# A change to a kernel

A Trainium2 kernel in raw Bass. Each change is traced through the code before it is run; then its result is given, and at the end why.

## The inputs

The reference program's inputs, by name, type and shape:

~~~text
dense_ctx: float32 [1024, 16]
ids: int32 [1024, 32]
tbl_0: float32 [12500, 32]
tbl_1: float32 [1000, 32]
tbl_2: float32 [1250, 32]
tbl_3: float32 [125000, 32]
tbl_4: float32 [1250, 32]
tbl_5: float32 [125000, 32]
tbl_6: float32 [1000, 32]
tbl_7: float32 [12500, 32]
tbl_8: float32 [125000, 32]
tbl_9: float32 [1250, 32]
tbl_10: float32 [12500, 32]
tbl_11: float32 [1250, 32]
tbl_12: float32 [1000, 32]
tbl_13: float32 [1250, 32]
tbl_14: float32 [1000, 32]
tbl_15: float32 [125000, 32]
tbl_16: float32 [1250, 32]
tbl_17: float32 [1250, 32]
tbl_18: float32 [1250, 32]
tbl_19: float32 [12500, 32]
tbl_20: float32 [1000, 32]
tbl_21: float32 [1000, 32]
tbl_22: float32 [1250, 32]
tbl_23: float32 [1000, 32]
tbl_24: float32 [1250, 32]
tbl_25: float32 [1000, 32]
tbl_26: float32 [125000, 32]
tbl_27: float32 [1250, 32]
tbl_28: float32 [125000, 32]
tbl_29: float32 [12500, 32]
tbl_30: float32 [1250, 32]
tbl_31: float32 [12500, 32]
W_top1: float32 [272, 512]
b_top1: float32 [512]
W_top2: float32 [512, 256]
b_top2: float32 [256]
W_top3: float32 [256, 1]
L0_rec_filter_0: float32 [1, 1024, 128]
L0_rec_filter_1: float32 [1, 4096, 128]
~~~

## The kernel

This version passes the check below. Lines that stand in the diff are not repeated here, as marked.

~~~python
import concourse.bass as bass
from concourse import mybir
from contextlib import ExitStack
F32 = mybir.dt.float32
F32R = mybir.dt.float32r
U32 = mybir.dt.uint32
ALU = mybir.AluOpType
ACT = mybir.ActivationFunctionType
AX = mybir.AxisListType
P = 128
BATCH, FIELDS, DIM = 1024, 32, 32
TILES = BATCH // P
N1, N2 = 128, 128
DENSE = 16
HID1, HID2 = 512, 256
STEPS = 4
GROUPS = TILES * DIM // STEPS
GROUPS_PER_TILE = DIM // STEPS
# ... lines 19 to 35 stand in the diff
def flat(g):
    return g[0] * 2 + g[1]
def is_first(g):
    return isinstance(g[0], int) and flat(g) == 0
def tile_of(group, most=TILES - 1):
    tile = group >> 3
# ... lines 42 to 47 stand in the diff
        def sb(name, shape, dt=F32):
            return ctx.enter_context(nc.sbuf_tensor(name, shape, dt))
        def pb(name):
            return ctx.enter_context(nc.psum_tensor(name, [P, 512], F32))
        def sem(name):
            return ctx.enter_context(nc.semaphore(name))
        ids_sb = sb("ids_sb", [P, TILES, FIELDS], mybir.dt.int32)
        index = sb("index", [P, 2, FIELDS], mybir.dt.int32)
        emb = sb("emb", [P, 2, FIELDS, DIM])
        emb_d = emb[:, :, :, :].rearrange("p t f d -> p t d f")
# ... lines 58 to 63 stand in the diff
        w0_sum = sb("w0_sum", [P, CHUNKS, N1])
        w0_hi = sb("w0_hi", [P, CHUNKS, N1], F32R)
        w0_lo = sb("w0_lo", [P, CHUNKS, N1], F32R)
        w1_hi = sb("w1_hi", [P, FIELDS * N2], F32R)
# ... lines 68 to 80 stand in the diff
        wt3 = sb("wt3", [P, HID2 // P])
        bt1 = sb("bt1", [P, HID1 // P])
# ... lines 83 to 92 stand in the diff
        gv_ps = [pb(f"gv_ps{i}") for i in range(RING_V)]
        tail_ps = [zt_ps, c_ps, *gs_ps, *gv_ps]
        ids_in = sem("ids_in")
        w0_in = sem("w0_in")
        w1_in = sem("w1_in")
        mlp_in = sem("mlp_in")
        out_done = sem("out_done")
        ident_ready = sem("ident_ready")
        index_ready = sem("index_ready")
        gathered = sem("gathered")
        w0_zeroed = sem("w0_zeroed")
        w0_summed = sem("w0_summed")
        w0_hi_ready = sem("w0_hi_ready")
        w0_ready = sem("w0_ready")
        w1_hi_ready = sem("w1_hi_ready")
        w1_ready = sem("w1_ready")
        xe_ready = sem("xe_ready")
        xs_ready = sem("xs_ready")
        z_ready = sem("z_ready")
        zt_ready = sem("zt_ready")
        z_hi_ready = sem("z_hi_ready")
        z_lo_ready = sem("z_lo_ready")
        chunk_done = sem("chunk_done")
        p_hi_ready = sem("p_hi_ready")
        p_lo_ready = sem("p_lo_ready")
        sum1_done = sem("sum1_done")
        gs_ready = sem("gs_ready")
# ... lines 120 to 130 stand in the diff
        h1_ready = sem("h1_ready")
        m2_done = sem("m2_done")
        h2_ready = sem("h2_ready")
        m3_done = sem("m3_done")
        y_ready = sem("y_ready")
        PAIRS_LOOPED = GROUPS // 2 - 1
        block = ctx.enter_context(nc.Block())
# ... lines 138 to 152 stand in the diff
            sp.dma_start(wt1[:, 0:2, :], w_top1[0:2 * P, :].rearrange("(a p) n -> p a n", p=P)).then_inc(mlp_in, 16)
            sp.dma_start(wt1[0:DENSE, 2, :], w_top1[2 * P:2 * P + DENSE, :]).then_inc(mlp_in, 16)
            sp.dma_start(wt2[:, :, :], w_top2.rearrange("(a p) n -> p a n", p=P)).then_inc(mlp_in, 16)
            sp.dma_start(wt3[:, :], w_top3).then_inc(mlp_in, 16)
            sp.dma_start(bt1[:, :], b_top1).then_inc(mlp_in, 16)
            sp.dma_start(bt2[:, :], b_top2).then_inc(mlp_in, 16)
            sp.wait_ge(y_ready, 2)
            sp.dma_start(out.rearrange("b n -> n b"), y_sb[:, :]).then_inc(out_done, 16)
            sp.wait_ge(out_done, 16)
        MLP_IN = 7 * 16
        @block.gpsimd
        def _(pool):
            def take_index(tile, buf, after):
                if after is not None:
                    pool.wait_ge(gathered, after)
                pool.tensor_copy(index[:, buf, :], ids_sb[:, bass.ds(tile, 1), :].rearrange("p a f -> p (a f)"))\
                    .then_inc(index_ready, 1)
            def gather(field, buf):
                pool.indirect_dma_start(
# ... lines 172 to 193 stand in the diff
                    for gt in range(GROUPS_PER_TILE):
                        if more and gt == 0:
                            tile = pair * 2 + odd
# ... lines 197 to 209 stand in the diff
            for field in range(FIELDS):
                gather(field, 0)
            pool.memset(ident[:, :], 0.0).then_inc(ident_ready, 1)
# ... lines 213 to 229 stand in the diff
                act.wait_ge(gathered, tile_of(flat(g)) * (FIELDS * 16) + FIELDS * 16)
            def copy_xe(g):
                tile, d = tile_of(flat(g)), (flat(g) & (GROUPS_PER_TILE - 1)) * STEPS
                src = emb_d[:, bass.ds(tile & 1, 1), bass.ds(d, STEPS), :].rearrange("p a d f -> p (a d) f")
                act.activation(xe[:, :, 0:FIELDS], src, ACT.Copy).then_inc(xe_ready, 1)
                act.activation(xe[:, :, FIELDS:XE], src[:, :, 0:XE - FIELDS], ACT.Copy).then_inc(xe_ready, 1)
            def copy_xs(g, buf):
                tile, d = tile_of(flat(g)), (flat(g) & (GROUPS_PER_TILE - 1)) * STEPS
# ... lines 238 to 259 stand in the diff
                nxt, par = later(g, 1), g[1]
                act.wait_ge(xs_ready, count(1, g, 0))
                for s in range(SLOTS):
                    if prepare and s == XE_SLOT:
                        act.wait_ge(z_ready, count(1, nxt, 0))
# ... lines 265 to 278 stand in the diff
                        copy_xs(nxt, 1 - par)
            act.wait_ge(w0_summed, 1)
            act.activation(w0_hi[:, :, :], w0_sum[:, :, :], ACT.Copy).then_inc(w0_hi_ready, 1)
            act.wait_ge(w1_in, 16)
            act.activation(w1_hi[:, :], w1_sb, ACT.Copy).then_inc(w1_hi_ready, 1)
            zero = (0, 0)
            wait_xe(zero)
            copy_xe(zero)
            copy_xs(zero, 0)
            act.wait_ge(z_ready, 1)
            copy_xe((0, 1))
            for k in range(CHUNKS):
                high(zero, k, k % 2)
            relu_high(zero, 0)
            act.wait_ge(w1_ready, 1)
            with act.Fori(0, PAIRS_LOOPED) as pair:
                for par in range(2):
                    period((pair, par), True, True)
            period((PAIRS_LOOPED, 0), True, False)
            period((PAIRS_LOOPED, 1), False, False)
            act.wait_ge(t_ready, 4)
            for a in range(2):
                act.activation(h0[:, 1, a * 512:(a + 1) * 512], tail_ps[a][:, :], ACT.Copy).then_inc(h0_ready, 1)
                act.activation(h0[0:DENSE, 2, a * 512:(a + 1) * 512], tail_ps[2 + a][0:DENSE, :], ACT.Copy)\
                    .then_inc(h0_ready, 1)
            for o in range(HID1 // P):
                for a in range(2):
                    act.wait_ge(m1_done, o * 2 + a + 1)
                    act.activation(h1[:, o, a * 512:(a + 1) * 512], tail_ps[4 + (o * 2 + a) % 4][:, :], ACT.Relu,
                                   bias=bt1[:, o:o + 1]).then_inc(h1_ready, 1)
            for o in range(HID2 // P):
                for a in range(2):
                    act.wait_ge(m2_done, o * 2 + a + 1)
                    act.activation(h2[:, o, a * 512:(a + 1) * 512], tail_ps[o * 2 + a][:, :], ACT.Relu,
                                   bias=bt2[:, o:o + 1]).then_inc(h2_ready, 1)
            for a in range(2):
                act.wait_ge(m3_done, a + 1)
# ... lines 316 to 332 stand in the diff
                                         in1=p_hi[:, buf, :].bitcast(F32), op0=ALU.max, op1=ALU.subtract)\
                    .then_inc(p_lo_ready, 1)
                if not (is_first(g)):
                    dve.wait_ge(sum1_done, count(1, g, -1))
# ... lines 337 to 375 stand in the diff
                            if s == LO_SLOT[k]:
# ... lines 377 to 430 stand in the diff
        @block.tensor
        def _(pe):
            def transpose_chunk(g, k):
                if k == 0:
# ... lines 435 to 459 stand in the diff
                pe.matmul(to, hi, w_lo, start=False, stop=False)
                pe.matmul(to, lo, w_hi, start=False, stop=True).then_inc(ready, 1)
            def period(g, layer1):
                nxt, par = later(g, 1), g[1]
                pe.wait_ge(p_lo_ready, count(1, g, 0))
                for s in range(SLOTS):
                    if layer1:
                        for k in range(CHUNKS):
                            if s == M_SLOT[k]:
                                multiply_chunk(nxt, k, ((1 - par) * CHUNKS + k) % 2)
                            if s == T_SLOT[k]:
                                transpose_chunk(nxt, k)
                    g_bank(g, s)
            pe.wait_ge(ident_ready, 2)
            for k in range(CHUNKS):
                transpose_chunk((0, 0), k)
                if k == 0:
                    pe.wait_ge(w0_ready, 1)
                multiply_chunk((0, 0), k, k % 2)
            pe.wait_ge(w1_ready, 1)
            with pe.Fori(0, PAIRS_LOOPED) as pair:
                for par in range(2):
# ... lines 482 to 493 stand in the diff
                                        ident[:, :])
                last.then_inc(t_ready, 1)
            pe.wait_ge(h0_ready, 5)
            for o in range(HID1 // P):
                for a in range(2):
                    i = o * 2 + a
                    if i >= 4:
                        pe.wait_ge(h1_ready, i - 3)
                    cols = slice(a * 512, (a + 1) * 512)
                    to = tail_ps[4 + i % 4][:, :]
                    pe.matmul(to, wt1[:, 0, o * P:(o + 1) * P], h0[:, 0, cols], start=True, stop=False)
                    pe.matmul(to, wt1[:, 1, o * P:(o + 1) * P], h0[:, 1, cols], start=False, stop=False)
                    pe.matmul(to, wt1[0:DENSE, 2, o * P:(o + 1) * P], h0[0:DENSE, 2, cols], start=False, stop=True)\
                        .then_inc(m1_done, 1)
            pe.wait_ge(h1_ready, 8)
            for o in range(HID2 // P):
                for a in range(2):
                    for k in range(HID1 // P):
                        last = pe.matmul(tail_ps[o * 2 + a][:, :], wt2[:, k, o * P:(o + 1) * P],
                                         h1[:, k, a * 512:(a + 1) * 512], start=(k == 0), stop=(k == HID1 // P - 1))
                    last.then_inc(m2_done, 1)
            pe.wait_ge(h2_ready, 4)
            for a in range(2):
                for k in range(HID2 // P):
                    last = pe.matmul(tail_ps[4 + a][0:1, :], wt3[:, k:k + 1], h2[:, k, a * 512:(a + 1) * 512],
                                     start=(k == 0), stop=(k == HID2 // P - 1))
                last.then_inc(m3_done, 1)
def kernel(**inputs):
    import numpy as np
    import concourse.bacc as bacc
    from concourse.bass_utils import run_bass_kernel_spmd
    nc = bacc.Bacc("TRN2", target_bir_lowering=False, num_devices=1)
    arrays = {}
    def dram(name, a):
        a = np.ascontiguousarray(a)
        arrays[name] = a
        return nc.dram_tensor(name, a.shape, mybir.dt.from_np(a.dtype), kind="ExternalInput").ap()
    w0 = np.asarray(inputs["L0_rec_filter_0"])[0]
    pairs = [(h, (h + k) % FIELDS) for k in range(OFFSETS) for h in range(FIELDS)][:PAIRS]
    ids = dram("ids", inputs["ids"])
    dense = dram("dense_ctx", inputs["dense_ctx"])
    tables = [dram(f"tbl_{f}", inputs[f"tbl_{f}"]) for f in range(FIELDS)]
    w_top1, w_top2 = dram("W_top1", inputs["W_top1"]), dram("W_top2", inputs["W_top2"])
    b_top1, b_top2, w_top3 = (
        dram(n, np.asarray(inputs[n]).reshape(-1, P).T) for n in ("b_top1", "b_top2", "W_top3"))
    w0_a = dram("w0_a", w0[np.array([h * FIELDS + m for h, m in pairs])])
    w0_b = dram("w0_b", w0[np.array([m * FIELDS + h for h, m in pairs])])
    w1 = dram("w1", np.asarray(inputs["L0_rec_filter_1"])[0])
    out = nc.dram_tensor("y", (BATCH, 1), F32, kind="ExternalOutput").ap()
    dlrm_tower(nc, ids, dense, tables, w_top1, b_top1, w_top2, b_top2, w_top3, w0_a, w0_b, w1, out)
    r = run_bass_kernel_spmd(nc, [arrays], core_ids=[0])
    return r.results[0]["y"]
~~~

## The check

Each version is built for the chip and then run in the instruction-level simulator with its race detector on. The run must end, and the outputs must be finite and agree with the reference within bounds. A version can fail by a data race, a semaphore race, a deadlock, NaN or inf, wrong values, a read of memory that it has not written, or a refusal by the build. The simulator fills memory that was never written with NaN and refuses most reads of bytes that still belong to an earlier tile.

## Change 1, to the kernel above

~~~diff
--- before.py
+++ after.py
@@ -19,17 +19,22 @@
 COLS = STEPS * P
 OFFSETS = FIELDS // 2 + 1
 PAIRS = FIELDS * (FIELDS // 2) + FIELDS // 2
-CHUNKS = -(-PAIRS // P)
-ZCOLS = CHUNKS * P
+FULL = FIELDS * (FIELDS // 2) // P
+CHUNKS = FULL + 1
+ORDER = [0, 1, 2, 4, 3]
+ZCOLS = FULL * P
 XE = FIELDS + FIELDS // 2
 BANKS = FIELDS * N2 // 512
 HPB = 512 // N2
 SLOTS = STEPS * BANKS
-HALF = SLOTS // 2
-HSTEP = BANKS // 2
+PATTERN = ["SVSSVSVS", "VSVSVSVS"] * (STEPS // 2)
+OWNER = "".join(PATTERN)
+S_BANKS, V_BANKS = OWNER.count("S"), OWNER.count("V")
+S_MOST = max(p.count("S") for p in PATTERN)
 RING_S, RING_V = 2, 4
 V_AHEAD = RING_V * HPB
-GATHERS_BY = [6, 6, 6, 6, 6, 2, 0, 0]
+TREE = [p.count("S") - 2 for p in PATTERN]
+GATHERS_BY = [5, 5, 5, 6, 6, 5, 0, 0]
 def count(per_group, g, event):
     pair, odd = g
     return pair * (2 * per_group) + (odd * per_group + event + 1)
@@ -42,6 +47,8 @@
     return tile if isinstance(tile, int) else tile.with_bounds(min_val=0, max_val=most)
 def later(g, n):
     return (g[0], g[1] + n)
+def own(s):
+    return OWNER[:s].count(OWNER[s]), OWNER[s - s % BANKS:s].count(OWNER[s])
 def dlrm_tower(nc, ids, dense, tables, w_top1, b_top1, w_top2, b_top2, w_top3, w0_a, w0_b, w1, out):
     ctx = ExitStack()
     with ctx:
@@ -58,6 +65,7 @@
         xe = sb("xe", [P, STEPS, XE])
         xs = sb("xs", [P, 2, STEPS, FIELDS])
         z = sb("z", [P, STEPS, ZCOLS])
+        z_far = sb("z_far", [P, STEPS * FIELDS])
         z_hi = sb("z_hi", [P, 2, COLS], F32R)
         z_lo = sb("z_lo", [P, 2, COLS], F32R)
         w0_sb = sb("w0_sb", [P, 2, CHUNKS, N1])
@@ -68,13 +76,13 @@
         w1_lo = sb("w1_lo", [P, FIELDS * N2], F32R)
         p_hi = sb("p_hi", [P, 2, COLS], F32R)
         p_lo = sb("p_lo", [P, 2, COLS], F32R)
-        scaled = sb("scaled", [P, 2, HSTEP * 512])
-        part_s = sb("part_s", [P, 2, N2])
-        part_v = sb("part_v", [P, 2, N2])
-        both_v = sb("both_v", [P, N2])
-        cur2 = sb("cur2", [P, N2])
+        scaled = sb("scaled", [P, 2, S_MOST * 512])
+        part_s = sb("part_s", [P, 2, STEPS, 2, N2])
+        part_v = sb("part_v", [P, 2, STEPS, 2, N2])
+        parts = sb("parts", [P, STEPS, 2, N2])
+        cur2 = sb("cur2", [P, STEPS, N2])
         sum1 = sb("sum1", [P, TILES, COLS])
-        sum2 = sb("sum2", [P, TILES + 1, N2])
+        sum2 = sb("sum2", [P, TILES + 1, STEPS * N2])
         ident = sb("ident", [P, P])
         wt1 = sb("wt1", [P, 3, HID1])
         wt2 = sb("wt2", [P, HID1 // P, HID2])
@@ -83,10 +91,12 @@
         bt2 = sb("bt2", [P, HID2 // P])
         dense_sb = sb("dense_sb", [P, TILES, DENSE])
         h0 = sb("h0", [P, 3, BATCH])
-        h1 = sb("h1", [P, HID1 // P, BATCH])
-        h2 = sb("h2", [P, HID2 // P, BATCH])
         y_sb = sb("y_sb", [1, BATCH])
-        w1_sb = scaled[:, :, :].rearrange("p a n -> p (a n)")
+        z2 = sb("z2", [P, TILES, N2])
+        flat_scaled = scaled[:, :, :].rearrange("p a n -> p (a n)")
+        w1_sb = flat_scaled[:, 0:FIELDS * N2]
+        h1 = flat_scaled[:, 0:HID1 // P * BATCH].rearrange("p (o b) -> p o b", b=BATCH)
+        h2 = z[:, :, :].rearrange("p c k -> p (c k)").rearrange("p (o b) -> p o b", b=BATCH)
         zt_ps = pb("zt_ps")
         c_ps = pb("c_ps")
         gs_ps = [pb(f"gs_ps{i}") for i in range(RING_S)]
@@ -120,11 +130,12 @@
         gv_ready = sem("gv_ready")
         gs_free = sem("gs_free")
         added = sem("added")
-        both_ready = sem("both_ready")
-        part_s_ready = sem("part_s_ready")
         tree = sem("tree")
+        folded = sem("folded")
+        parts_ready = sem("parts_ready")
         cur2_ready = sem("cur2_ready")
         sum2_done = sem("sum2_done")
+        z2_ready = sem("z2_ready")
         t_ready = sem("t_ready")
         h0_ready = sem("h0_ready")
         m1_done = sem("m1_done")
@@ -138,15 +149,16 @@
         @block.sync
         def _(sp):
             sp.dma_start(ids_sb[:, :, :], ids.rearrange("(t p) f -> p t f", p=P)).then_inc(ids_in, 16)
-            full = (CHUNKS - 1) * P
             sp.wait_ge(w0_zeroed, 1)
-            sp.dma_start(w0_sb[:, 0, 0:CHUNKS - 1, :],
-                         w0_a[0:full, :].rearrange("(c p) n -> p c n", p=P)).then_inc(w0_in, 16)
-            sp.dma_start(w0_sb[0:PAIRS - full, 0, CHUNKS - 1, :], w0_a[full:PAIRS, :]).then_inc(w0_in, 16)
+            sp.dma_start(w0_sb[:, 0, 0:FULL, :],
+                         w0_a[0:ZCOLS, :].rearrange("(c p) n -> p c n", p=P)).then_inc(w0_in, 16)
             sp.dma_start(w0_sb[FIELDS:P, 1, 0, :], w0_b[FIELDS:P, :]).then_inc(w0_in, 16)
-            sp.dma_start(w0_sb[:, 1, 1:CHUNKS - 1, :],
-                         w0_b[P:full, :].rearrange("(c p) n -> p c n", p=P)).then_inc(w0_in, 16)
-            sp.dma_start(w0_sb[0:PAIRS - full, 1, CHUNKS - 1, :], w0_b[full:PAIRS, :]).then_inc(w0_in, 16)
+            sp.dma_start(w0_sb[:, 1, 1:FULL, :],
+                         w0_b[P:ZCOLS, :].rearrange("(c p) n -> p c n", p=P)).then_inc(w0_in, 16)
+            for c in range(STEPS):
+                rows = slice(c * FIELDS, c * FIELDS + PAIRS - ZCOLS)
+                sp.dma_start(w0_sb[rows, 0, FULL, :], w0_a[ZCOLS:PAIRS, :]).then_inc(w0_in, 16)
+                sp.dma_start(w0_sb[rows, 1, FULL, :], w0_b[ZCOLS:PAIRS, :]).then_inc(w0_in, 16)
             sp.dma_start(w1_sb.rearrange("p (h n) -> p h n", n=N2),
                          w1.rearrange("(h m) n -> m h n", m=N1)).then_inc(w1_in, 16)
             sp.dma_start(dense_sb[:, :, :], dense.rearrange("(t p) k -> p t k", p=P)).then_inc(mlp_in, 16)
@@ -172,22 +184,25 @@
                     out=emb[:, buf, field, :], out_offset=None, in_=tables[field],
                     in_offset=bass.IndirectOffsetOnAxis(ap=index[:, buf, field:field + 1].bitcast(U32), axis=0),
                 ).then_inc(gathered, 16)
-            def add_up(pair, step):
-                n = pair * (2 * GROUPS_PER_TILE * STEPS) + step
-                buf = step % 2
-                pool.wait_ge(gs_free, n * HSTEP + HSTEP + RING_S)
-                pool.tensor_tensor(scaled[:, buf, 0:1024], scaled[:, buf, 0:1024], scaled[:, buf, 1024:2048],
-                                   ALU.add).then_inc(tree, 1)
-                pool.wait_ge(tree, n * 3 + 1)
-                pool.tensor_tensor(scaled[:, buf, 0:512], scaled[:, buf, 0:512], scaled[:, buf, 512:1024],
-                                   ALU.add).then_inc(tree, 1)
-                pool.wait_ge(tree, n * 3 + 2)
-                pool.tensor_tensor(scaled[:, buf, 0:256], scaled[:, buf, 0:256], scaled[:, buf, 256:512],
-                                   ALU.add).then_inc(tree, 1)
-                pool.wait_ge(tree, n * 3 + 3)
-                pool.wait_ge(cur2_ready, n + 1)
-                pool.tensor_tensor(part_s[:, buf, :], scaled[:, buf, 0:128], scaled[:, buf, 128:256],
-                                   ALU.add).then_inc(part_s_ready, 1)
+            def add_up(pair, group, c):
+                g = pair * (2 * GROUPS_PER_TILE) + group
+                buf, banks = scaled[:, c % 2, :], PATTERN[c].count("S")
+                here = g * S_BANKS + RING_S + sum(p.count("S") for p in PATTERN[:c])
+                done = g * sum(TREE) + sum(TREE[:c])
+                pool.wait_ge(gs_free, here + 4)
+                pool.tensor_tensor(buf[:, 0:1024], buf[:, 0:1024], buf[:, 1024:2048], ALU.add).then_inc(tree, 1)
+                pool.wait_ge(tree, done + 1)
+                pool.tensor_tensor(buf[:, 0:512], buf[:, 0:512], buf[:, 512:1024], ALU.add).then_inc(tree, 1)
+                for b in range(4, banks):
+                    pool.wait_ge(gs_free, here + b + 1)
+                    pool.wait_ge(tree, done + b - 2)
+                    pool.tensor_tensor(buf[:, 0:512], buf[:, 0:512], buf[:, b * 512:(b + 1) * 512],
+                                       ALU.add).then_inc(tree, 1)
+                if c == 0:
+                    pool.wait_ge(parts_ready, g + 1)
+                pool.wait_ge(tree, done + banks - 2)
+                to = part_s[:, group % 2, c, :, :].rearrange("p a n -> p (a n)")
+                pool.tensor_tensor(to, buf[:, 0:256], buf[:, 256:512], ALU.add).then_inc(folded, 1)
             def two_tiles(pair, last):
                 for odd in range(2):
                     more = not (last and odd)
@@ -197,13 +212,13 @@
                             pool.wait_ge(xs_ready, tile * GROUPS_PER_TILE + 1)
                             take_index(tile + 1, 1 - odd, tile * (FIELDS * 16) + FIELDS * 16)
                             pool.wait_ge(index_ready, tile + 2)
-                        add_up(pair, (odd * GROUPS_PER_TILE + gt) * STEPS)
+                        add_up(pair, odd * GROUPS_PER_TILE + gt, 0)
                         if more:
                             at = sum(GATHERS_BY[:gt])
                             for field in range(at, at + GATHERS_BY[gt]):
                                 gather(field, 1 - odd)
                         for c in range(1, STEPS):
-                            add_up(pair, (odd * GROUPS_PER_TILE + gt) * STEPS + c)
+                            add_up(pair, odd * GROUPS_PER_TILE + gt, c)
             pool.wait_ge(ids_in, 16)
             take_index(0, 0, None)
             pool.wait_ge(index_ready, 1)
@@ -213,17 +228,18 @@
             pool.wait_ge(ident_ready, 1)
             pool.affine_select(out=ident[:, :], in_=ident[:, :], compare_op=ALU.not_equal, fill=1.0,
                                base=0, pattern=[[-1, P]], channel_multiplier=1).then_inc(ident_ready, 1)
-            pool.memset(part_s[:, :, :], 0.0).then_inc(part_s_ready, 2)
+            pool.memset(part_s[:, :, :, :, :], 0.0).then_inc(folded, 2)
             with pool.Fori(0, TILES // 2 - 1) as pair:
                 two_tiles(pair, False)
             two_tiles(TILES // 2 - 1, True)
-        T_SLOT = [1 + 5 * k for k in range(CHUNKS)]
+        T_SLOT = [0, 5, 10, 15, 19]
         HI_SLOT = T_SLOT
-        LO_SLOT = [2 + 5 * k for k in range(CHUNKS)]
-        M_SLOT = [5 + 5 * k for k in range(CHUNKS)]
-        P_HI_SLOT, P_LO_SLOT = 26, 27
-        XE_SLOT, XS_SLOT = 8, 16
-        Z_SLOT = [23, 25, 29, 31]
+        LO_SLOT = [t + 1 for t in T_SLOT]
+        M_SLOT = [5, 10, 15, 19, 23]
+        P_HI_SLOT, P_LO_SLOT = 24, 25
+        XE_SLOT, XS_SLOT = 17, 8
+        Z_SLOT = [28, 31]
+        JOIN_SLOT = [12, 13, 14]
         @block.scalar
         def _(act):
             def wait_xe(g):
@@ -238,22 +254,25 @@
                 src = emb_d[:, bass.ds(tile & 1, 1), bass.ds(d, STEPS), :].rearrange("p a d f -> p (a d) f")
                 act.activation(xs[:, buf, :, :], src, ACT.Copy).then_inc(xs_ready, 1)
             def high(g, k, buf):
+                cols = P if ORDER[k] == FULL else COLS
                 act.wait_ge(zt_ready, count(CHUNKS, g, k))
                 if not (is_first(g) and k < 2):
                     act.wait_ge(chunk_done, count(CHUNKS, g, k - 2))
-                act.activation(z_hi[:, buf, :], zt_ps[:, :], ACT.Copy).then_inc(z_hi_ready, 1)
+                act.activation(z_hi[:, buf, 0:cols], zt_ps[:, 0:cols], ACT.Copy).then_inc(z_hi_ready, 1)
             def relu_high(g, buf):
                 act.wait_ge(chunk_done, count(CHUNKS, g, CHUNKS - 1))
                 act.activation(p_hi[:, buf, :], c_ps[:, :], ACT.Relu).then_inc(p_hi_ready, 1)
-            def scale_bank(g, c, q):
-                i = c * HSTEP + q
-                act.wait_ge(gs_ready, count(HALF, g, i))
-                if q == 0:
-                    act.wait_ge(part_s_ready, count(STEPS, g, c))
+            def scale_bank(g, s):
+                c, q = s // BANKS, s % BANKS
+                i, at = own(s)
+                if at == 0:
+                    act.wait_ge(folded, count(STEPS, g, c))
+                act.wait_ge(gs_ready, count(S_BANKS, g, i))
+                bank = gs_ps[(g[1] % 2 * S_BANKS + i) % RING_S]
                 for j in range(HPB):
-                    h = 2 * q * HPB + j
-                    last = act.activation(scaled[:, c % 2, (q * HPB + j) * N2:(q * HPB + j + 1) * N2],
-                                          gs_ps[i % RING_S][:, j * N2:(j + 1) * N2], ACT.Copy,
+                    h = q * HPB + j
+                    last = act.activation(scaled[:, c % 2, (at * HPB + j) * N2:(at * HPB + j + 1) * N2],
+                                          bank[:, j * N2:(j + 1) * N2], ACT.Copy,
                                           scale=xs[:, g[1] % 2, c, h:h + 1])
                 last.then_inc(gs_free, 1)
             def period(g, layer1, prepare):
@@ -265,14 +284,14 @@
                         wait_xe(later(g, 2))
                     if layer1:
                         if s == XS_SLOT:
-                            act.wait_ge(added, V_AHEAD + count(HALF * HPB, g, -1))
+                            act.wait_ge(added, V_AHEAD + count(V_BANKS * HPB, g, -1))
                         for k in range(CHUNKS):
                             if s == HI_SLOT[k]:
                                 high(nxt, k, ((1 - par) * CHUNKS + k) % 2)
                         if s == P_HI_SLOT:
                             relu_high(nxt, 1 - par)
-                    if s % 2 == 0:
-                        scale_bank(g, s // BANKS, s % BANKS // 2)
+                    if OWNER[s] == "S":
+                        scale_bank(g, s)
                     if prepare and s == XE_SLOT:
                         copy_xe(later(g, 2))
                     if layer1 and s == XS_SLOT:
@@ -316,17 +335,21 @@
                 act.activation(y_sb[:, a * 512:(a + 1) * 512], tail_ps[4 + a][0:1, :], ACT.Copy).then_inc(y_ready, 1)
         @block.vector
         def _(dve):
-            def products(c):
-                row = xe[:, c, 0:FIELDS]
+            def products(half):
+                row = xe[:, 2 * half, 0:FIELDS]
                 part = row.ap[0]
-                here = bass.AP(row.tensor, row.offset, [part, [0, OFFSETS], [1, FIELDS]])
-                beyond = bass.AP(row.tensor, row.offset, [part, [1, OFFSETS], [1, FIELDS]])
-                to = z[:, c, 0:OFFSETS * FIELDS].rearrange("p (k h) -> p k h", h=FIELDS)
+                here = bass.AP(row.tensor, row.offset, [part, [XE, 2], [0, OFFSETS - 1], [1, FIELDS]])
+                beyond = bass.AP(row.tensor, row.offset, [part, [XE, 2], [1, OFFSETS - 1], [1, FIELDS]])
+                to = z[:, 2 * half:2 * half + 2, :].rearrange("p c (k h) -> p c k h", h=FIELDS)
                 return dve.tensor_tensor(to, here, beyond, ALU.mult)
+            def far_products():
+                return dve.tensor_tensor(z_far[:, :].rearrange("p (c h) -> p c h", h=FIELDS),
+                                         xe[:, :, 0:FIELDS], xe[:, :, FIELDS // 2:XE], ALU.mult)
             def low(g, k, buf):
+                cols = P if ORDER[k] == FULL else COLS
                 dve.wait_ge(z_hi_ready, count(CHUNKS, g, k))
-                dve.tensor_tensor(z_lo[:, buf, :], zt_ps[:, :], z_hi[:, buf, :].bitcast(F32), ALU.subtract)\
-                    .then_inc(z_lo_ready, 1)
+                dve.tensor_tensor(z_lo[:, buf, 0:cols], zt_ps[:, 0:cols], z_hi[:, buf, 0:cols].bitcast(F32),
+                                  ALU.subtract).then_inc(z_lo_ready, 1)
             def relu_low(g, buf):
                 dve.wait_ge(p_hi_ready, count(1, g, 0))
                 dve.scalar_tensor_tensor(out=p_lo[:, buf, :], in0=c_ps[:, :], scalar=0.0,
@@ -337,39 +360,48 @@
                 total = sum1[:, bass.ds(tile_of(flat(g)), 1), :].rearrange("p a n -> p (a n)")
                 dve.scalar_tensor_tensor(out=total, in0=c_ps[:, :], scalar=0.0, in1=total,
                                          op0=ALU.max, op1=ALU.add).then_inc(sum1_done, 1)
-            def scale_and_add(g, c, q):
-                i = c * HSTEP + q
-                dve.wait_ge(gv_ready, count(HALF, g, i))
+            def scale_and_add(g, s):
+                c, q = s // BANKS, s % BANKS
+                i, at = own(s)
+                dve.wait_ge(gv_ready, count(V_BANKS, g, i))
+                bank = gv_ps[(g[1] % 2 * V_BANKS + i) % RING_V]
                 for j in range(HPB):
-                    n, h = q * HPB + j, (2 * q + 1) * HPB + j
-                    src, run = gv_ps[i % RING_V][:, j * N2:(j + 1) * N2], part_v[:, n % 2, :]
+                    h = q * HPB + j
+                    src, run = bank[:, j * N2:(j + 1) * N2], part_v[:, g[1] % 2, c, j % 2, :]
                     by = xs[:, g[1] % 2, c, h:h + 1]
-                    if n < 2:
-                        if n == 0:
-                            dve.wait_ge(both_ready, count(STEPS, g, c))
+                    if at == 0 and j < 2:
                         op = dve.tensor_scalar(run, src, by, None, ALU.mult)
                     else:
-                        dve.wait_ge(added, V_AHEAD + count(HALF * HPB, g, c * HSTEP * HPB + n - 2))
+                        dve.wait_ge(added, V_AHEAD + count(V_BANKS * HPB, g, i * HPB + j - 2))
                         op = dve.scalar_tensor_tensor(out=run, in0=src, scalar=by, in1=run,
                                                       op0=ALU.mult, op1=ALU.add)
                     op.then_inc(added, 1)
-            def join(g, c):
-                dve.wait_ge(added, V_AHEAD + count(HALF * HPB, g, (c + 1) * HSTEP * HPB - 1))
-                dve.wait_ge(cur2_ready, count(STEPS, g, c) + 1)
-                dve.tensor_tensor(both_v[:, :], part_v[:, 0, :], part_v[:, 1, :], ALU.add).then_inc(both_ready, 1)
-            def finish(g, c):
-                dve.wait_ge(both_ready, count(STEPS, g, c))
-                dve.wait_ge(part_s_ready, count(STEPS, g, c) + 1)
-                dve.wait_ge(sum2_done, count(STEPS, g, c))
-                dve.tensor_tensor(cur2[:, :], both_v[:, :], part_s[:, (c + 1) % 2, :], ALU.add).then_inc(cur2_ready, 1)
-                dve.wait_ge(cur2_ready, count(STEPS, g, c) + 1)
-                tile = tile_of(flat(g) + (GROUPS_PER_TILE if c else GROUPS_PER_TILE - 1), TILES)
-                total = sum2[:, bass.ds(tile, 1), :].rearrange("p a n -> p (a n)")
-                dve.scalar_tensor_tensor(out=total, in0=cur2[:, :], scalar=0.0, in1=total,
-                                         op0=ALU.max, op1=ALU.add).then_inc(sum2_done, 1)
+            def join(g, stage):
+                buf = (g[1] + 1) % 2
+                if stage == 0:
+                    dve.wait_ge(folded, count(STEPS, g, 0) + 1)
+                    dve.wait_ge(added, V_AHEAD + count(V_BANKS * HPB, g, -1))
+                    dve.tensor_tensor(parts[:, :, :, :], part_v[:, buf, :, :, :], part_s[:, buf, :, :, :],
+                                      ALU.add).then_inc(parts_ready, 1)
+                if stage == 1:
+                    dve.wait_ge(parts_ready, count(1, g, 0) + 1)
+                    dve.tensor_tensor(cur2[:, :, :], parts[:, :, 0, :], parts[:, :, 1, :], ALU.add)\
+                        .then_inc(cur2_ready, 1)
+                if stage == 2:
+                    dve.wait_ge(cur2_ready, count(1, g, 0))
+                    dve.wait_ge(sum2_done, count(1, g, 0))
+                    tile = tile_of(flat(g) + GROUPS_PER_TILE - 1, TILES)
+                    total = sum2[:, bass.ds(tile, 1), :].rearrange("p a n -> p (a n)")
+                    dve.scalar_tensor_tensor(out=total, in0=cur2[:, :, :].rearrange("p c n -> p (c n)"), scalar=0.0,
+                                             in1=total, op0=ALU.max, op1=ALU.add).then_inc(sum2_done, 1)
+            def prepare_products(g):
+                dve.wait_ge(xe_ready, count(2, g, 1))
+                if not is_first(g):
+                    dve.wait_ge(zt_ready, count(CHUNKS, g, -1))
             def period(g, layer1, prepare):
                 nxt, par = later(g, 1), g[1]
                 dve.wait_ge(xs_ready, count(1, g, 0))
+                dve.wait_ge(parts_ready, count(1, g, 0))
                 for s in range(SLOTS):
                     if layer1:
                         for k in range(CHUNKS):
@@ -377,54 +409,48 @@
                                 low(nxt, k, ((1 - par) * CHUNKS + k) % 2)
                         if s == P_LO_SLOT:
                             relu_low(nxt, 1 - par)
-                    if prepare:
-                        for c in range(STEPS):
-                            if s == Z_SLOT[c]:
-                                if c == 0:
-                                    dve.wait_ge(xe_ready, count(2, later(g, 2), 1))
-                                    dve.wait_ge(zt_ready, count(CHUNKS, nxt, CHUNKS - 1))
-                                last = products(c)
-                                if c == STEPS - 1:
-                                    last.then_inc(z_ready, 1)
-                    c, q = s // BANKS, s % BANKS // 2
-                    if s % BANKS == BANKS - 1:
-                        finish(g, c)
-                    if s % 2:
-                        scale_and_add(g, c, q)
-                    if s % BANKS == BANKS - 1:
-                        join(g, c)
+                    if prepare and s == Z_SLOT[0]:
+                        prepare_products(later(g, 2))
+                        products(0)
+                        far_products()
+                    if prepare and s == Z_SLOT[1]:
+                        products(1).then_inc(z_ready, 1)
+                    for stage in range(3):
+                        if s == JOIN_SLOT[stage]:
+                            join(g, stage)
+                    if OWNER[s] == "V":
+                        scale_and_add(g, s)
             dve.memset(w0_sb[:, :, :, :], 0.0).then_inc(w0_zeroed, 1)
-            dve.memset(z[:, :, OFFSETS * FIELDS:ZCOLS], 0.0).then_inc(gs_free, RING_S)
-            dve.memset(part_v[:, :, :], 0.0).then_inc(added, V_AHEAD)
-            dve.memset(sum1[:, :, :], 0.0)
-            dve.memset(cur2[:, :], 0.0).then_inc(cur2_ready, 1)
+            dve.memset(part_v[:, :, :, :, :], 0.0).then_inc(added, V_AHEAD)
+            dve.memset(parts[:, :, :, :], 0.0).then_inc(parts_ready, 1)
+            dve.memset(sum1[:, :, :], 0.0).then_inc(gs_free, RING_S)
             dve.memset(sum2[:, :, :], 0.0).then_inc(sum2_done, 1)
-            dve.memset(both_v[:, :], 0.0).then_inc(both_ready, 1)
-            dve.wait_ge(w0_in, 5 * 16)
+            dve.wait_ge(w0_in, (3 + 2 * STEPS) * 16)
             dve.tensor_tensor(w0_sum[:, :, :], w0_sb[:, 0, :, :], w0_sb[:, 1, :, :], ALU.add).then_inc(w0_summed, 1)
             dve.wait_ge(w0_hi_ready, 1)
             dve.tensor_tensor(w0_lo[:, :, :], w0_sum[:, :, :], w0_hi[:, :, :].bitcast(F32), ALU.subtract)\
                 .then_inc(w0_ready, 1)
             dve.wait_ge(w1_hi_ready, 1)
             dve.tensor_tensor(w1_lo[:, :], w1_sb, w1_hi[:, :].bitcast(F32), ALU.subtract).then_inc(w1_ready, 1)
-            dve.wait_ge(xe_ready, 2)
-            for c in range(STEPS):
-                last = products(c)
-            last.then_inc(z_ready, 1)
-            for k in range(CHUNKS):
-                low((0, 0), k, k % 2)
-            relu_low((0, 0), 0)
-            dve.wait_ge(xe_ready, 4)
-            dve.wait_ge(zt_ready, CHUNKS)
-            for c in range(STEPS):
-                last = products(c)
-            last.then_inc(z_ready, 1)
+            for g in ((0, 0), (0, 1)):
+                prepare_products(g)
+                products(0)
+                far_products()
+                products(1).then_inc(z_ready, 1)
+                if is_first(g):
+                    for k in range(CHUNKS):
+                        low(g, k, k % 2)
+                    relu_low(g, 0)
             with dve.Fori(0, PAIRS_LOOPED) as pair:
                 for par in range(2):
                     period((pair, par), True, True)
             period((PAIRS_LOOPED, 0), True, False)
             period((PAIRS_LOOPED, 1), False, False)
-            finish((PAIRS_LOOPED, 1), STEPS)
+            for stage in range(3):
+                join((PAIRS_LOOPED, 2), stage)
+            dve.wait_ge(sum2_done, GROUPS + 2)
+            dve.tensor_reduce(z2[:, :, :], sum2[:, 1:TILES + 1, :].rearrange("p t (c n) -> p t n c", n=N2),
+                              AX.X, ALU.add).then_inc(z2_ready, 1)
             dve.wait_ge(sum1_done, GROUPS)
             dve.tensor_reduce(h0[:, 0, :].rearrange("p (t b) -> p t b", b=P),
                               sum1[:, :, :].rearrange("p t (c b) -> p t b c", b=P), AX.X, ALU.add).then_inc(h0_ready, 1)
@@ -435,25 +461,35 @@
                     pe.wait_ge(z_ready, count(1, g, 0))
                 if not (is_first(g) and k == 0):
                     pe.wait_ge(z_lo_ready, count(CHUNKS, g, k - 1))
-                for c in range(STEPS):
-                    last = pe.transpose(zt_ps[:, c * P:(c + 1) * P], z[:, c, k * P:(k + 1) * P], ident[:, :])
+                if ORDER[k] == FULL:
+                    last = pe.transpose(zt_ps[:, 0:P], z_far[:, :], ident[:, :])
+                else:
+                    for c in range(STEPS):
+                        last = pe.transpose(zt_ps[:, c * P:(c + 1) * P], z[:, c, ORDER[k] * P:(ORDER[k] + 1) * P],
+                                            ident[:, :])
                 last.then_inc(zt_ready, 1)
             def multiply_chunk(g, k, buf):
-                if k == 0 and not (is_first(g)):
+                if k == 0 and not is_first(g):
                     pe.wait_ge(sum1_done, count(1, g, -1))
                 pe.wait_ge(z_lo_ready, count(CHUNKS, g, k))
-                pe.matmul(c_ps[:, :], w0_hi[:, k, :], z_hi[:, buf, :], start=(k == 0), stop=False)
-                pe.matmul(c_ps[:, :], w0_hi[:, k, :], z_lo[:, buf, :], start=False, stop=False)
-                pe.matmul(c_ps[:, :], w0_lo[:, k, :], z_hi[:, buf, :], start=False, stop=(k == CHUNKS - 1))\
-                    .then_inc(chunk_done, 1)
+                for n, (w, x) in enumerate(((w0_hi, z_hi), (w0_hi, z_lo), (w0_lo, z_hi))):
+                    if ORDER[k] == FULL:
+                        for c in range(STEPS):
+                            rows = slice(c * FIELDS, (c + 1) * FIELDS)
+                            last = pe.matmul(c_ps[:, c * P:(c + 1) * P], w[rows, FULL, :], x[rows, buf, 0:P],
+                                             start=False, stop=False)
+                    else:
+                        last = pe.matmul(c_ps[:, :], w[:, ORDER[k], :], x[:, buf, :],
+                                         start=(k == 0 and n == 0), stop=(k == CHUNKS - 1 and n == 2))
+                last.then_inc(chunk_done, 1)
             def g_bank(g, s):
-                c, q, i = s // BANKS, s % BANKS, s // 2
-                ready, ring = (gv_ready, gv_ps) if s % 2 else (gs_ready, gs_ps)
-                if s % 2:
-                    pe.wait_ge(added, count(HALF * HPB, g, (i + 1) * HPB - 1))
+                c, q, (i, _) = s // BANKS, s % BANKS, own(s)
+                if OWNER[s] == "V":
+                    pe.wait_ge(added, count(V_BANKS * HPB, g, (i + 1) * HPB - 1))
+                    to, ready = gv_ps[(g[1] % 2 * V_BANKS + i) % RING_V][:, :], gv_ready
                 else:
-                    pe.wait_ge(gs_free, count(HALF, g, i))
-                to = ring[i % len(ring)][:, :]
+                    pe.wait_ge(gs_free, count(S_BANKS, g, i))
+                    to, ready = gs_ps[(g[1] % 2 * S_BANKS + i) % RING_S][:, :], gs_ready
                 hi, lo = (p[:, g[1] % 2, c * P:(c + 1) * P] for p in (p_hi, p_lo))
                 w_hi, w_lo = (w[:, q * 512:(q + 1) * 512] for w in (w1_hi, w1_lo))
                 pe.matmul(to, hi, w_hi, start=True, stop=False)
@@ -482,12 +518,12 @@
                     period((pair, par), True)
             period((PAIRS_LOOPED, 0), True)
             period((PAIRS_LOOPED, 1), False)
-            pe.wait_ge(sum2_done, GROUPS * STEPS + 2)
-            pe.wait_ge(gs_free, GROUPS * HALF + RING_S)
+            pe.wait_ge(z2_ready, 1)
+            pe.wait_ge(gs_free, GROUPS * S_BANKS + RING_S)
             pe.wait_ge(mlp_in, MLP_IN)
             for a in range(2):
                 for t in range(4):
-                    last = pe.transpose(tail_ps[a][:, t * P:(t + 1) * P], sum2[:, 1 + a * 4 + t, :], ident[:, :])
+                    last = pe.transpose(tail_ps[a][:, t * P:(t + 1) * P], z2[:, a * 4 + t, :], ident[:, :])
                 last.then_inc(t_ready, 1)
                 for t in range(4):
                     last = pe.transpose(tail_ps[2 + a][0:DENSE, t * P:(t + 1) * P], dense_sb[:, a * 4 + t, :],
~~~

### Trace

1. Hunks in order.
- Constants: `FULL`=4, `CHUNKS`=5, `ZCOLS`=512, `PAIRS`=528. `PATTERN` gives S counts 5,4,5,4, so `S_BANKS`=18, `V_BANKS`=14, `TREE`=[3,2,3,2]. `GATHERS_BY` sums to 32.
- `own(s)`: index within the owner, per group and per step.
- New `z_far`, `parts`, `z2`; `scaled`, `part_s`, `part_v`, `cur2`, `sum2` resized; `h1` aliases `scaled`, `h2` aliases `z`.
- New semaphores `folded`, `parts_ready`, `z2_ready`.
- SP: 11 DMAs on `w0_in`; far weights at partitions 0, 32, 64, 96.
- Pool: `add_up` rewritten; memset gives `folded` +2.
- New slot tables.
- ACT: `high` narrowed for the far chunk; `scale_bank` by owner.
- DVE: `products`, `far_products`, `low`, `scale_and_add`, three-stage `join`, prologue, `z2` reduce.
- PE: far transpose, far matmuls on 32-row slices into `c_ps`, `g_bank` by owner, tail reads `z2`.

2. SBUF per partition, changed items in bytes. `z` 10240→8192, `z_far` +512, `scaled` 16384→20480, `part_s` and `part_v` 1024→8192 each, `both_v` 512→`parts` 4096, `cur2` 512→2048, `sum2` 4608→18432, `h1` −16384, `h2` −8192, `z2` +4096. Net +15360. New total: ids 1024, index 256, emb 8192, xe 768, xs 1024, z and z_far 8704, z_hi/z_lo 8192, w0 group 12800, w1_hi/lo 32768, p 8192, scaled 20480, parts group 22528, sum1 16384, sum2 18432, ident 512, wt1 6144, wt2 4096, small about 550, h0 12288, y_sb 4096, z2 4096: about 191,500 bytes. That is some 20 KiB under the roughly 208 KiB usable. PSUM stays at 8 banks.

3. Weights. 3+8=11 DMAs match `wait_ge(w0_in, (3 + 2 * STEPS) * 16)`. `rows` covers 16 partitions in each block of 32; the others keep the memset zero. `z_far` column c*32+h holds xe[h]·xe[h+16] for all 32 h, finite, and h≥16 meets zero weights. The removed memset of the `z` tail is not needed, since `products` fills 16×32=512 columns for every c.

4. Far matmuls. For k=3, `ORDER[3]`=4: `pe.matmul(c_ps[:, c * P:(c + 1) * P], w[rows, FULL, :], x[rows, buf, 0:P], start=False, stop=False)` for c=0..3, three times over. Operands start at partitions 0, 32, 64, 96, so K=32 and each matmul lands in its own row group. The Trainium skill, TensorE: Matmul & The Clock Gate, states that such matmuls run concurrently, starting a few ns apart. All four write partitions 0–127 of `c_ps`, which is one 2 KiB bank of 512 fp32; only the columns differ. Does anything separate them? The 12 matmuls carry no wait, and only the last one has `then_inc(chunk_done, 1)`. The Trainium skill, PSUM — Partial Sum Buffer, states that different row tiles cannot access one bank at the same time, that software must synchronise them, and that two such writes into one bank and quadrant raise the collision error at 4 or more fp32 columns. Here each writes 128 columns. This is a PSUM bank conflict, first met in the prologue at `multiply_chunk((0, 0), 3, 1)` and again in every group. The arithmetic alone would be right: k=0 clears the bits and sets them over all 512 columns, so the far terms accumulate.

5. Legality of those operands. Start 96 is among the allowed tile positions. The operands are `F32R`, and whether float32r is accepted with a 32-row tile the Trainium skill does not say; the verdict does not rest on it. `here` and `beyond` have a partition dim plus three, with step `XE` inside the row; the largest offset is 48+15+31=94 <96. `parts` with `part_v[:, buf]` is contiguous, all starting at partition 0.

6. Slot order across engines. `T_SLOT` 0,5,10,15,19 and `M_SLOT` 5,10,15,19,23. At s=5 PE runs the loop k=0 (multiply) before k=1 (transpose). Both need `z_lo_ready` for k=0, raised at DVE slot 1 after `high` at ACT slot 0. `high` k=2 at slot 10 needs `chunk_done` of k=0 (slot 5). `relu_high` at 24 needs k=4 at 23. The wait `z_ready` at XE_SLOT 17 refers to products made in the previous period. `products` at slot 28 waits for `zt_ready` `count(CHUNKS, g+2, -1)` = 5(g+2), the last transpose of group g+1, at slot 19. No cycle among these.

7. `folded` and `gs_free`. `scale_bank` waits `folded` ≥ 4g+c+1; starting from 2, this means fold 4g+c−2, the last user of buffer c%2, is done. The w1 staging in `scaled` is released by `act.wait_ge(w1_ready, 1)`. For g=0, c=0: `here`=2, wait 6 means four banks scaled; b=4 waits 7, the fifth. c=1: `here`=7, wait 11 means banks 5–8. `tree`: c=0 waits 1, 2, then 3; c=1 has `done`=3, waits 4 then 5. Last trip g=63, c=3: `here`=1134+2+14=1150, wait 1154 = 64·18+2, reachable. PE waits `gs_free` ≥ 18g+i+1, which frees bank i−2; 18 is even, so the ring index is continuous.

8. V ring. The index (14·par+i)%4 is continuous since 28%4=0. PE waits `added` ≥ 56g+4(i+1); with 16 preset, this covers bank i−4. In `scale_and_add` the wait on element i·4+j−2 orders each `run` behind its last writer. Every c has V banks (3 or 4), so both `j % 2` halves get initialised at `at == 0`.

9. `join`. In period g it handles group g−1, `buf`=(par+1)%2. Stage 0 waits `folded` ≥ 4g+2, meaning 4g folds, all of group g−1. `parts_ready` starts at 1 and reaches g+2 after the join of period g. Pool's wait g+1 and DVE's wait g+1 at period start both mean the join of period g−1 has read the buffer of group g−2 before it is overwritten. Is `parts` overwritten while stage 1 of the previous period reads it, or `cur2` while stage 2 reads it? The previous stage 2 waited on `cur2_ready`, which closes `parts`. For `cur2`, stage 1 waits only on `parts_ready`; the earlier stage 2 read is on the same DVE queue, dozens of instructions earlier, with semaphore-waited DVE operations between. A detector might flag it, but later than step 4. At g=0 the join reads `part_s[:, 1]`, zeroed behind `folded` ≥ 2, and `part_v` behind `added` ≥ 16; it adds into `sum2` row 0 (7>>3), and group 0 goes to row 1.

10. Tail. 65 joins give `sum2_done` = 66 = `GROUPS + 2`. `h1` in `scaled`: written after `m1_done`, behind `z2_ready`, behind the last join's `folded` ≥ 258, so all Pool reads are done. `h2` views 2048 floats as [2, 1024], and `z` was last read by transposes long finished. `sum1` memset lost no guard it had, and now carries `gs_free` +2.

11. Weighing. Counts, space and first writes close. One fault follows from the printed lines on every schedule: the four row-tile matmuls of the far chunk write the single bank `c_ps` with no synchronisation, starting in the prologue. The same-queue reuse of `cur2` is a weaker, later candidate of the same class. The forecast is a data race in the form of a PSUM bank conflict.

Verdict before the run: it fails with a data race (chance of passing: 22 in 100).

### Result

The version failed with a data race.

~~~text
PsumBankConflict: PSUM bank conflict (core 0): PE WRITE(c_ps) and the earlier PE WRITE(c_ps) both use PSUM bank 1, partitions 0-31, and nothing orders them: the earlier instruction is PE instruction #23 and engine PE is only synchronized with PE instructions through #22. PSUM collision: two Tensor Engine matmuls from different row tiles (stationary operands at SBUF partitions 0 and 32, tiling mode 32x128) write the same PSUM bank quadrant (partitions 0-127 and 0-127) without ordering. The PE array runs different row tiles of one tiling mode concurrently; on trn2 this is NRT error 1004 (PSUM_COLLISION) at 4 or more fp32 columns per matmul and silently wrong sums at 1-2 columns.
Prior Instruction I-3816 :  PE Matmult wait:S[z_lo_ready]>=4 out=[dt.float32@c_ps_set:[[512, 128], [1, 128]]] in=[dt.float32r@z_hi_set+512:[[1024, 32], [1, 128]], dt.float32r@w0_hi_set+512:[[640, 32], [1, 128]]] start_tensor_calc=False stop_tensor_calc=False tile_size=(32, 128) tile_position=(0, 0) 
Current Instruction I-3817 :  PE Matmult out=[dt.float32@c_ps_set+128:[[512, 128], [1, 128]]] in=[dt.float32r@z_hi_set+33280:[[1024, 32], [1, 128]], dt.float32r@w0_hi_set+20992:[[640, 32], [1, 128]]] start_tensor_calc=False stop_tensor_calc=False tile_size=(32, 128) tile_position=(32, 0) 
~~~

## Trying a fix

Step 4 found this: PE instructions #22 and #23 are its first two far matmuls, on `z_hi` and `w0_hi` rows from 0 and 32, both writing `c_ps`, bank 1. Zero-padded weights per step, at full K=128, put all twelve in one row tile, without extra waits.

~~~diff
--- before.py
+++ after.py
@@ -69,8 +69,8 @@
         z_hi = sb("z_hi", [P, 2, COLS], F32R)
         z_lo = sb("z_lo", [P, 2, COLS], F32R)
-        w0_sb = sb("w0_sb", [P, 2, CHUNKS, N1])
-        w0_sum = sb("w0_sum", [P, CHUNKS, N1])
-        w0_hi = sb("w0_hi", [P, CHUNKS, N1], F32R)
-        w0_lo = sb("w0_lo", [P, CHUNKS, N1], F32R)
+        w0_sb = sb("w0_sb", [P, 2, FULL + STEPS, N1])
+        w0_sum = sb("w0_sum", [P, FULL + STEPS, N1])
+        w0_hi = sb("w0_hi", [P, FULL + STEPS, N1], F32R)
+        w0_lo = sb("w0_lo", [P, FULL + STEPS, N1], F32R)
         w1_hi = sb("w1_hi", [P, FIELDS * N2], F32R)
         w1_lo = sb("w1_lo", [P, FIELDS * N2], F32R)
@@ -158,6 +158,6 @@
             for c in range(STEPS):
                 rows = slice(c * FIELDS, c * FIELDS + PAIRS - ZCOLS)
-                sp.dma_start(w0_sb[rows, 0, FULL, :], w0_a[ZCOLS:PAIRS, :]).then_inc(w0_in, 16)
-                sp.dma_start(w0_sb[rows, 1, FULL, :], w0_b[ZCOLS:PAIRS, :]).then_inc(w0_in, 16)
+                sp.dma_start(w0_sb[rows, 0, FULL + c, :], w0_a[ZCOLS:PAIRS, :]).then_inc(w0_in, 16)
+                sp.dma_start(w0_sb[rows, 1, FULL + c, :], w0_b[ZCOLS:PAIRS, :]).then_inc(w0_in, 16)
             sp.dma_start(w1_sb.rearrange("p (h n) -> p h n", n=N2),
                          w1.rearrange("(h m) n -> m h n", m=N1)).then_inc(w1_in, 16)
@@ -476,6 +476,5 @@
                     if ORDER[k] == FULL:
                         for c in range(STEPS):
-                            rows = slice(c * FIELDS, (c + 1) * FIELDS)
-                            last = pe.matmul(c_ps[:, c * P:(c + 1) * P], w[rows, FULL, :], x[rows, buf, 0:P],
+                            last = pe.matmul(c_ps[:, c * P:(c + 1) * P], w[:, FULL + c, :], x[:, buf, 0:P],
                                              start=False, stop=False)
                     else:
~~~

Every far matmul now spans all 128 rows, so queue order suffices. The whole-tile memset of `w0_sb` leaves zeros outside 16 rows per far slice, and the `z_hi` and `z_lo` columns read are written and finite, so sums hold. Eleven DMAs still match `w0_in`. The four weight tensors grow by 7,680 bytes per partition, to about 199,200, within the usable space. The remaining risk is a later fault hidden so far, such as the reuse of `cur2`. Chance of passing: 84 in 100.

The patched version passed the check.

The pass confirms the cure: full-height far matmuls form one row tile and no wait is added; the patched version was not run on a chip. In the try's cause, "PE instructions #22 and #23" is misread: the message calls the earlier far write #23, and #22 is the last instruction PE is synchronized through. Given up are the 32-row tiles and 7,680 bytes per partition.

## Why change 1 failed

The Trainium skill, PSUM — Partial Sum Buffer, gives the rule: two matmuls from different row tiles of one tiling mode must not write one bank quadrant unsynchronised, disjoint columns or not. At 4 or more fp32 columns the chip raises error 1004, so the kernel would fail on a chip too. Before the change every chunk was multiplied over all 128 partitions, in one row tile, where queue order was enough.

The trace in hindsight. The forecast was right, and step 4 decided it by the real cause and place; `z_lo_ready>=4` matches k=3 of group (0, 0). Step 2's figures hold: the listed changes sum to +15360 and the total is about 191,500. Step 9's "dozens of instructions earlier" holds for the last join too, since eight V banks of four operations each stand between stage 2 of the last period and the (PAIRS_LOOPED, 2) stages. Step 4's "The 12 matmuls carry no wait" is inexact for the first of them, which carries `z_lo_ready>=4` in the message; no wait stands between the twelve, so its conclusion is untouched. The result settles step 5: the build accepted float32r on 32-row tiles. The patched version leaves `join` unchanged, and the `cur2` doubt raised no failure there.

To carry over. When a change slices matmul operands to start at partitions 0, 32, 64 or 96, check whether two matmuls from different row tiles of one tiling mode write one PSUM bank quadrant with no wait between them; disjoint columns do not separate them.
